# A change to a kernel

A Trainium2 kernel in Tile for eight cores. Each change is traced through the code before it is run; then its result is given, and at the end why.

## The inputs

From the reference program:

~~~python
kernel_name = 'mk_macaron_d1_jaxref_r8_404431'
~~~

The reference program's inputs, by name, type and shape, before any split over the cores:

~~~text
L0_attn_x: bfloat16 [1, 1024, 256]
L0_attn_W_c: bfloat16 [256, 64]
L0_attn_W_cp: bfloat16 [256, 192]
L0_attn_W_qc: bfloat16 [192, 2048]
L0_attn_W_qr: bfloat16 [192, 1024]
L0_attn_W_kc: bfloat16 [64, 2048]
L0_attn_W_kr: bfloat16 [256, 64]
L0_attn_W_v: bfloat16 [64, 2048]
L0_attn_W_o: bfloat16 [2048, 256]
L0_attn_W_idx: bfloat16 [256, 1024]
L0_attn_W_gate: bfloat16 [256, 8]
L0_attn_W_sq: bfloat16 [128, 128]
L0_attn_W_sk: bfloat16 [128, 128]
L0_attn_W_sv: bfloat16 [128, 128]
L0_attn_W_iout: bfloat16 [128, 256]
L0_ffn_gate_w: bfloat16 [8, 256]
L0_ffn_expert_w: bfloat16 [8, 256, 256]
L0_ffn_expert_b: bfloat16 [8, 256]
~~~

## The kernel

This version passes the check below.

~~~python
import numpy as np
import ml_dtypes
import concourse.bass as bass
from concourse import mybir
G = [list(range(8))]
F32, BF, FH = mybir.dt.float32, mybir.dt.bfloat16, mybir.dt.float16
A = mybir.AluOpType
AF = mybir.ActivationFunctionType
AX = mybir.AxisListType
SCALE = 1.0 / np.sqrt(192.0)
NEG = -1.0e30
def input_shard_spec():
    cols = (None, ("core_a", "core_b", "hbm"))
    return {
        "L0_attn_W_qc": cols,
        "L0_attn_W_qr": cols,
        "L0_attn_W_kc": cols,
        "L0_attn_W_v": cols,
        "L0_attn_W_o": (("core_a", "core_b", "hbm"), None),
        "L0_attn_W_idx": cols,
    }
def _as32(a):
    return np.ascontiguousarray(a).view(np.float32)
def _tables():
    inv = 1.0 / 10000.0 ** (np.arange(0, 64, 2).astype(np.float32) / 64)
    fr = np.outer(np.arange(1024, dtype=np.float32), inv)
    cos, sin = np.cos(fr).astype(np.float32), np.sin(fr).astype(np.float32)
    cc = np.concatenate([cos, cos], 1)
    ss = np.concatenate([-sin, sin], 1)
    tab = np.zeros((8, 128, 264), np.float32)
    sel = np.zeros((8, 8, 128), np.float32)
    for r in range(8):
        t = 8 * np.arange(128) + r
        kt = np.zeros((128, 256), np.float16)
        kt[64:, 0:128] = cc[t].T * SCALE
        kt[64:, 128:256] = ss[t].T * SCALE
        tab[r, :, 0:128] = _as32(kt)
        tab[r, :, 128:192] = _as32(np.concatenate([cc[t], ss[t]], 1).astype(np.float16))
        q = 8 * (np.arange(128) % 16) + r
        key = 8 * (np.arange(128) % 16) + np.arange(128) // 16
        mask = np.where(key[None, :] > q[:, None], NEG, 0.0).astype(ml_dtypes.bfloat16)
        tab[r, :, 192:256] = _as32(mask)
        tab[r, :, 256:264] = 128 * np.arange(8)[None, :] + np.arange(128)[:, None]
        sel[r, r, :] = 1.0
    st = np.zeros((128, 128), np.float32)
    st[:, 0:64] = _as32(np.eye(128).astype(ml_dtypes.bfloat16))
    st[:, 64:128] = _as32(np.eye(128).astype(np.float16))
    return tab, sel, st
def kernel(tc, ins, outs):
    nc = tc.nc
    x = ins["L0_attn_x"]
    out = outs[0]
    tab_np, sel_np, st_np = _tables()
    tab_d = nc.inline_tensor(tab_np, name="tabs")
    st_d = nc.inline_tensor(st_np, name="statics")
    sel_d = nc.inline_tensor(sel_np, name="sels")
    with (
        tc.sbuf_pool(name="sb", bufs=1) as sb,
        tc.sbuf_pool(name="wk", bufs=3) as wk,
        tc.psum_pool(name="pa", bufs=1) as pa4,
        tc.psum_pool(name="ps", bufs=2) as ps,
        tc.manual_schedule(),
    ):
        turn = [0]
        def psS():
            turn[0] ^= 1
            k = 1 - turn[0]
            return pa4.tile([128, 1024], F32, name=f"psS{k}", tag=f"S{k}", bufs=1, offset=4096 * k)
        def psY(k, dt=F32):
            return pa4.tile([128, 512 if dt == F32 else 1024], dt, name=f"psY{k}", tag=f"Y{k}", bufs=1, offset=2048 * k)
        def psT(dt=FH):
            return ps.tile([128, 512 if dt == F32 else 1024], dt, name="psT", tag="T", bufs=2)
        def psO(dt=F32):
            return ps.tile([128, 512 if dt == F32 else 1024], dt, name="psO", tag="O", bufs=1)
        def psX(dt=F32):
            return ps.tile([128, 512 if dt == F32 else 1024], dt, name="psX", tag="X", bufs=1)
        nc.scalar.preload_act_table_set("natural_log_exp_and_others")
        we = sb.tile([128, 16, 256], BF, name="we")
        wev = ins["L0_ffn_expert_w"].rearrange("e (h o) d -> o (e h) d", h=2)
        def load_we(eng, j):
            eng.dma_start(out=we[:, 4 * j:4 * j + 4, :], in_=wev[:, 4 * j:4 * j + 4, :])
        xb = sb.tile([128, 256], BF, name="xb")
        xv = x[0].rearrange("(k r) d -> k r d", r=8)
        eb = sb.tile([8, 256], BF, name="eb")
        gw = sb.tile([8, 256], BF, name="gw")
        st = sb.tile([128, 128], F32, name="st")
        load_we(nc.sync, 0)
        nc.scalar.dma_start(out=st[:], in_=st_d[:, :])
        load_we(nc.scalar, 1)
        nc.scalar.dma_start(out=gw[:], in_=ins["L0_ffn_gate_w"][:, :])
        nc.scalar.dma_start(out=eb[:], in_=ins["L0_ffn_expert_b"][:, :])
        pid = nc.sync.partition_id()
        mine = bass.ds(pid, 1)
        nc.sync.dma_start(out=xb[:], in_=xv[:, mine, :].rearrange("k a d -> k (a d)"))
        load_we(nc.sync, 2)
        load_we(nc.sync, 3)
        wqc = sb.tile([96, 2, 2, 128], BF, name="wqc")
        nc.scalar.dma_start(out=wqc[:], in_=ins["L0_attn_W_qc"].rearrange("(c p) (g n) -> p c g n", p=96, g=2))
        wkv = sb.tile([64, 2, 2, 128], BF, name="wkv")
        for j, n in enumerate(("L0_attn_W_kc", "L0_attn_W_v")):
            nc.sync.dma_start(out=wkv[:, j], in_=ins[n].rearrange("p (g n) -> p g n", g=2))
        wqr = sb.tile([96, 2, 2, 64], BF, name="wqr")
        nc.sync.dma_start(out=wqr[:], in_=ins["L0_attn_W_qr"].rearrange("(c p) (g n) -> p c g n", p=96, g=2))
        wo = sb.tile([128, 2, 256], BF, name="wo")
        nc.sync.dma_start(out=wo[:], in_=ins["L0_attn_W_o"].rearrange("(g p) n -> p g n", p=128))
        tab = sb.tile([128, 264], F32, name="tab")
        nc.sync.dma_start(out=tab[:], in_=tab_d[mine].rearrange("a p c -> (a p) c"))
        selm = sb.tile([8, 128], F32, name="selm")
        nc.sync.dma_start(out=selm[:], in_=sel_d[mine].rearrange("a p c -> (a p) c"))
        wz = sb.tile([128, 512], BF, name="wz")
        nc.vector.memset(wz[:], 0.0)
        idb = st[:, 0:64].bitcast(BF)
        idh = st[:, 64:128].bitcast(FH)
        idf = sb.tile([128, 128], F32, name="idf")
        nc.gpsimd.tensor_copy(idf[:], idb)
        wk_in = sb.tile([128, 2, 128], BF, name="wk_in")
        nc.gpsimd.dma_start(out=wk_in[:, :, 0:64], in_=ins["L0_attn_W_c"].rearrange("(c p) n -> p c n", p=128))
        nc.gpsimd.dma_start(out=wk_in[:, :, 64:128], in_=ins["L0_attn_W_kr"].rearrange("(c p) n -> p c n", p=128))
        wcp = sb.tile([128, 2, 192], BF, name="wcp")
        nc.gpsimd.dma_start(out=wcp[:], in_=ins["L0_attn_W_cp"].rearrange("(c p) n -> p c n", p=128))
        wgt = sb.tile([128, 2, 8], BF, name="wgt")
        nc.gpsimd.dma_start(out=wgt[:], in_=ins["L0_attn_W_gate"].rearrange("(c p) n -> p c n", p=128))
        wio = sb.tile([128, 128], BF, name="wio")
        widx = sb.tile([128, 2, 128], BF, name="widx")
        wsss = sb.tile([128, 3, 128], BF, name="wsss")
        def late_loads():
            nc.gpsimd.dma_start(out=wio[:], in_=ins["L0_attn_W_iout"][:, 0:128])
            nc.gpsimd.dma_start(out=widx[:], in_=ins["L0_attn_W_idx"].rearrange("(c p) n -> p c n", p=128))
            for j, n in enumerate(("L0_attn_W_sq", "L0_attn_W_sk", "L0_attn_W_sv")):
                nc.gpsimd.dma_start(out=wsss[:, j, :], in_=ins[n][:, :])
        late_loads()
        tokid = tab[:, 256:264]
        ktab = tab[64:128, 0:128].bitcast(FH)
        qtab = tab[:, 128:192].bitcast(FH)
        qcos, qsin = qtab[:, 0:64], qtab[:, 64:128]
        maskb = tab[:, 192:256].bitcast(BF)
        ones128 = sb.tile([128, 128], BF, name="ones128")
        nc.vector.memset(ones128[:], 1.0)
        onesh = sb.tile([8, 128], FH, name="onesh")
        nc.vector.memset(onesh[:], 1.0)
        epst = sb.tile([128, 1], F32, name="epst")
        nc.vector.memset(epst[:], 1e-5)
        V = sb.tile([128, 8, 65], FH, name="V")
        pw = psO()
        def fill(k, n=512, to=None):
            to = pw[:, 0:n] if to is None else to
            for _ in range(k):
                nc.tensor.matmul(to, lhsT=wz[:, 0:128], rhs=wz[:, 0:to.shape[-1]], start=True, stop=True)
        fill(5)
        fill(1, 256)
        def ln_stats(src, n, act=True):
            stats = sb.tile([128, 6], F32, name=f"stats{n}")
            nc.vector.bn_stats(out=stats[:], in_=src)
            mv = sb.tile([128, 2], F32, name=f"mv{n}")
            nc.vector.bn_aggr(out=mv[:], in_=stats[:])
            rstd = sb.tile([128, 1], F32, name=f"rstd{n}")
            if act:
                ln_act(mv, rstd)
            return mv, rstd
        def ln_act(mv, rstd):
            nc.scalar.activation(out=rstd[:], in_=mv[:, 1:2], func=AF.Ln, bias=epst[:])
            nc.scalar.activation(out=rstd[:], in_=rstd[:], func=AF.Exp, scale=-0.5)
        def ln_apply(dst, src, mv, rstd):
            nc.vector.tensor_scalar(out=dst, in0=src, scalar1=mv[:, 0:1], scalar2=rstd[:],
                                    op0=A.subtract, op1=A.mult)
        def tr2(src, n, dt=FH):
            p = psT(dt)
            for c in range(2):
                nc.tensor.transpose(p[:, c * 128:(c + 1) * 128], src[:, c * 128:(c + 1) * 128],
                                    idh if dt == FH else idb)
            t = sb.tile([128, 2, 128], dt, name=f"tr{n}")
            nc.vector.tensor_copy(t[:].rearrange("p c t -> p (c t)"), p[:, 0:256])
            return t
        def gating(L, r, n):
            m8 = sb.tile([128, 8], F32, name=f"m8{n}")
            nc.vector.max(out=m8[:], in_=L)
            nm = sb.tile([128, 1], F32, name=f"nm{n}")
            nc.vector.tensor_scalar(out=nm[:], in0=m8[:, 0:1], scalar1=r, scalar2=-1.0, op0=A.mult, op1=A.mult)
            E = sb.tile([128, 8], F32, name=f"E{n}")
            nc.scalar.activation(out=E[:], in_=L, func=AF.Exp, bias=nm[:], scale=r)
            def rest():
                wm = sb.tile([128, 8], F32, name=f"wm{n}")
                den = sb.tile([128, 1], F32, name=f"den{n}")
                nc.vector.scalar_tensor_tensor(out=wm[:], in0=L, scalar=m8[:, 1:2], in1=E[:],
                                               op0=A.is_ge, op1=A.mult, accum_out=den[:])
                nc.vector.reciprocal(out=den[:], in_=den[:])
                w = sb.tile([128, 8], F32, name=f"w{n}")
                nc.vector.tensor_scalar(out=w[:], in0=wm[:], scalar1=den[:], scalar2=0.5, op0=A.mult, op1=A.mult)
                return w
            return rest
        class Moe:
            def __init__(self, n):
                self.n = n
                self.ys = {}
                self.t = sb.tile([128, 8, 256], FH, name=f"moet{n}")
                self.acc = None
            def accum(self):
                if self.acc is None:
                    self.acc = psO()
                return self.acc
            def src(self, e):
                if e in self.ys and e >= 4:
                    return self.ys[e][:, 0:256]
                if e < 4 and e not in self.ys:
                    self.ys[e] = psY(e)
                b = e % 4 if 4 not in self.ys else e % 6
                return self.ys[b][:, 256 * (e // 4):256 * (e // 4) + 256]
            def dense(self, es, xT):
                for e in es:
                    for c in range(2):
                        nc.tensor.matmul(self.src(e), lhsT=xT[:, c, :], rhs=weT[:, c, 256 * e:256 * e + 256],
                                         start=(c == 0), stop=(c == 1))
            def wh(self, w):
                self.whs = sb.tile([128, 8], FH, name=f"wh{self.n}")
                nc.vector.tensor_copy(self.whs[:], w[:])
            def whT_mm(self, p=None):
                self.whp = psX(FH) if p is None else p
                nc.tensor.transpose(self.whp[0:8, 0:128], self.whs[:], idh)
            def whT_cp(self):
                self.whTs = sb.tile([8, 128], FH, name=f"whT{self.n}")
                nc.vector.tensor_copy(self.whTs[:], self.whp[0:8, 0:128])
            def whT(self):
                self.whT_mm()
                self.whT_cp()
            def bias(self, start, stop=False):
                nc.tensor.matmul(self.accum()[:, 0:256], lhsT=self.whTs[:], rhs=eb[:], start=start, stop=stop)
            def evac(self, es, w):
                for e in es:
                    if e % 2 == 0:
                        nc.vector.tensor_scalar(out=self.t[:, e, :], in0=self.src(e), scalar1=w[:, e:e + 1],
                                                scalar2=None, op0=A.mult)
                    else:
                        nc.scalar.activation(out=self.t[:, e, :], in_=self.src(e), func=AF.Copy, scale=w[:, e:e + 1])
            def sum(self, es, last=False):
                for e in es:
                    nc.tensor.matmul(self.accum()[:, 0:256], lhsT=idh, rhs=self.t[:, e, :], start=False, stop=last)
        weT = sb.tile([128, 2, 2048], BF, name="weT")
        def tr_we(j, ps2):
            for c in range(2):
                for b in range(4):
                    nc.tensor.transpose(ps2[c][:, b * 128:(b + 1) * 128], we[:, 4 * j + b, c * 128:(c + 1) * 128], idb)
        def cp_we(j, c, ps2):
            if c == 0:
                nc.vector.tensor_copy(weT[:, 0, j * 512:(j + 1) * 512], ps2[0][:, 0:512])
            else:
                nc.scalar.copy(out=weT[:, 1, j * 512:(j + 1) * 512], in_=ps2[1][:, 0:512])
        t0 = (psT(BF), psT(BF))
        tr_we(0, t0)
        cp_we(0, 0, t0)
        cp_we(0, 1, t0)
        gwp = psX(BF)
        for c in range(2):
            nc.tensor.transpose(gwp[:, c * 8:(c + 1) * 8], gw[:, c * 128:(c + 1) * 128], idb[0:8, 0:8])
        gwT = sb.tile([128, 2, 8], BF, name="gwT")
        nc.vector.tensor_copy(gwT[:].rearrange("p c t -> p (c t)"), gwp[:, 0:16])
        mv1, r1 = ln_stats(xb[:], "1")
        xT0 = sb.tile([128, 2, 128], BF, name="xT0")
        px = psO(BF)
        for c in range(2):
            nc.tensor.transpose(px[:, c * 128:(c + 1) * 128], xb[:, c * 128:(c + 1) * 128], idb)
        nc.vector.tensor_copy(xT0[:].rearrange("p c t -> p (c t)"), px[:, 0:256])
        lg = psX()
        for c in range(2):
            nc.tensor.matmul(lg[:, 0:8], lhsT=ones128[:], rhs=gwT[:, c, :], start=(c == 0), stop=(c == 1))
        t1 = (psY(2, BF), psY(3, BF))
        tr_we(1, t1)
        for c in range(2):
            nc.tensor.matmul(lg[:, 8:16], lhsT=xT0[:, c, :], rhs=gwT[:, c, :], start=(c == 0), stop=(c == 1))
        lgs = sb.tile([128, 8], F32, name="lgs")
        nc.vector.tensor_copy(lgs[:], lg[:, 0:8])
        nmu = sb.tile([128, 1], F32, name="nmu")
        nc.vector.tensor_scalar(out=nmu[:], in0=mv1[:, 0:1], scalar1=-1.0, scalar2=None, op0=A.mult)
        L1 = sb.tile([128, 8], F32, name="L1")
        nc.vector.scalar_tensor_tensor(out=L1[:], in0=lgs[:], scalar=nmu[:], in1=lg[:, 8:16],
                                       op0=A.mult, op1=A.add)
        xh1 = sb.tile([128, 256], FH, name="xh1")
        ln_apply(xh1[:], xb[:], mv1, r1)
        cp_we(1, 1, t1)
        px = psO(FH)
        for c in range(2):
            nc.tensor.transpose(px[:, c * 128:(c + 1) * 128], xh1[:, c * 128:(c + 1) * 128], idh)
        gate1 = gating(L1[:], r1[:], "1")
        xT1 = sb.tile([128, 2, 128], FH, name="xT1")
        nc.vector.tensor_copy(xT1[:].rearrange("p c t -> p (c t)"), px[:, 0:256])
        cp_we(1, 0, t1)
        t2 = (psT(BF), psT(BF))
        tr_we(2, t2)
        m1 = Moe("1")
        m1.dense((0, 1), xT1)
        w1 = gate1()
        t3 = (psX(BF), psO(BF))
        tr_we(3, t3)
        cp_we(2, 1, t2)
        cp_we(2, 0, t2)
        m1.dense((2, 3), xT1)
        cp_we(3, 1, t3)
        m1.evac((0, 1), w1)
        cp_we(3, 0, t3)
        p = psT(BF)
        for g in range(2):
            for c in range(2):
                nc.tensor.transpose(p[:, (g * 2 + c) * 96:(g * 2 + c + 1) * 96], wqc[:, c, g, :], idb[0:96, 0:96])
        for g in range(2):
            for j in range(2):
                nc.tensor.transpose(p[:, 384 + (g * 2 + j) * 64:384 + (g * 2 + j + 1) * 64], wkv[:, j, g, :],
                                    idb[0:64, 0:64])
        wT = sb.tile([128, 768], BF, name="wT")
        m1.dense((4, 5), xT1)
        m1.evac((2, 3), w1)
        m1.wh(w1)
        nc.vector.tensor_copy(wT[:, 0:640], p[:, 0:640])
        QWm = sb.tile([96, 2, 2, 128], FH, name="QWm")
        for c in range(2):
            nc.gpsimd.tensor_copy(
                QWm[:, c, :, 64:128].rearrange("p h (two j) -> p h two j", two=2),
                wqr[:, c].rearrange("p h (j two) -> p h two j", two=2))
        nc.tensor.matmul(m1.accum()[:, 0:256], lhsT=idb, rhs=xb[:], start=True, stop=False)
        m1.sum((0, 1))
        m1.dense((6, 7), xT1)
        m1.whT_mm()
        m1.evac((4, 5), w1)
        pq0 = psT(F32)
        for g in range(2):
            for c in range(2):
                nc.tensor.matmul(pq0[0:96, (c * 2 + g) * 64:(c * 2 + g + 1) * 64],
                                 lhsT=wT[:, (g * 2 + c) * 96:(g * 2 + c + 1) * 96],
                                 rhs=wT[:, 384 + g * 128:384 + g * 128 + 64], start=True, stop=True)
        m1.sum((2, 3, 4, 5))
        m1.evac((6, 7), w1)
        m1.whT_cp()
        m1.sum((6, 7))
        m1.bias(False, True)
        x1p = m1.acc[:, 0:256]
        p = psT(BF)
        nc.tensor.transpose(p[:, 0:128], wio[:], idb)
        nc.scalar.copy(out=QWm[:, :, :, 0:64], in_=pq0[0:96, 0:256].rearrange("p (c h n) -> p c h n", c=2, h=2))
        Mm = sb.tile([128, 256], FH, name="Mm")
        Nr = sb.tile([128, 256], FH, name="Nr")
        MA = sb.tile([128, 8, 256], FH, name="MA")
        pm = psY(0)
        pn = psY(1)
        for g in range(2):
            nc.tensor.matmul(pm[64 * g:64 * g + 64, 0:256], lhsT=wT[:, 384 + g * 128 + 64:384 + g * 128 + 128],
                             rhs=wo[:, g, :], start=True, stop=True)
        mv2, r2 = ln_stats(x1p, "2", act=False)
        x1 = sb.tile([128, 256], F32, name="x1")
        nc.scalar.copy(out=x1[:], in_=x1p)
        ln_act(mv2, r2)
        nc.scalar.copy(out=wT[:, 640:768], in_=p[:, 0:128])
        nc.scalar.activation(out=Mm[:], in_=pm[:, 0:256], func=AF.Copy, scale=float(1.0 / SCALE))
        for g in range(2):
            nc.tensor.matmul(pn[:, 0:256], lhsT=wT[:, 640:768], rhs=wo[:, g, :], start=(g == 0), stop=(g == 1))
        fill(3, to=psY(2))
        wkx = sb.tile([128, 2, 192], BF, name="wkx")
        nc.gpsimd.tensor_copy(wkx[:, :, 0:64], wk_in[:, :, 0:64])
        wkr = wk_in[:, :, 64:128].rearrange("p c (j two) -> p c two j", two=2)
        nc.gpsimd.tensor_copy(wkx[:, :, 64:128].rearrange("p c (two j) -> p c two j", two=2), wkr)
        for u in range(2):
            nc.gpsimd.tensor_copy(wkx[:, :, 128 + 32 * u:160 + 32 * u], wkr[:, :, 1 - u, :])
        wg32 = sb.tile([128, 2, 8], F32, name="wg32")
        nc.gpsimd.tensor_copy(wg32[:], wgt[:])
        nc.gpsimd.memset(V[:, :, 64:65], 1.0)
        QW = sb.tile([96, 8, 512], FH, name="QW")
        with tc.collective(replica_groups=G, shared_outs=[QW[:]], sems=1, stream="w") as cc:
            (recv,) = cc.sems
            inc = cc.remote_dma_broadcast_einops(QW[:], QWm[:].rearrange("p c h n -> p (c h n)"),
                                                 remote_sem=recv, repeat="R p f -> S p R f")
            cc.wait_inc(recv, inc, acquire=[QW[:]])
        xh2 = sb.tile([128, 256], FH, name="xh2")
        ln_apply(xh2[:], x1[:], mv2, r2)
        xT2 = tr2(xh2, "x2")
        pk = psX()
        pkr = psT(F32)
        for c in range(2):
            nc.tensor.matmul(pkr[64:128, 0:128], lhsT=wkx[:, c, 64:128], rhs=xT2[:, c, :], start=(c == 0), stop=(c == 1))
        for c in range(2):
            nc.tensor.matmul(pkr[64:128, 128:256], lhsT=wkx[:, c, 128:192], rhs=xT2[:, c, :],
                             start=(c == 0), stop=(c == 1))
        for c in range(2):
            nc.tensor.matmul(pk[0:64, 0:128], lhsT=wkx[:, c, 0:64], rhs=xT2[:, c, :], start=(c == 0), stop=(c == 1))
        pc = psT(F32)
        cpT = sb.tile([96, 2, 128], FH, name="cpT")
        for m in range(2):
            for c in range(2):
                nc.tensor.matmul(pc[0:96, m * 128:(m + 1) * 128], lhsT=wcp[:, c, m * 96:(m + 1) * 96],
                                 rhs=xT2[:, c, :], start=(c == 0), stop=(c == 1))
        kT = sb.tile([128, 128], FH, name="kT")
        kt1 = sb.tile([128, 2, 128], F32, name="kt1")
        nc.scalar.activation(out=kT[0:64, :], in_=pk[0:64, 0:128], func=AF.Copy, scale=float(SCALE))
        nc.vector.tensor_tensor(out=kt1[64:128].rearrange("p a t -> p (a t)"), in0=pkr[64:128, 0:256], in1=ktab,
                                op=A.mult)
        nc.vector.tensor_tensor(out=kT[64:128, :], in0=kt1[64:128, 0, :], in1=kt1[64:128, 1, :], op=A.add)
        nc.scalar.copy(out=Nr[:], in_=pn[:, 0:256])
        nc.scalar.copy(out=cpT[:].rearrange("p c t -> p (c t)"), in_=pc[0:96, 0:256])
        KA = sb.tile([128, 8, 128], FH, name="KA")
        with tc.collective(replica_groups=G, shared_outs=[KA[:]], sems=1, stream="k") as cc:
            (recv,) = cc.sems
            inc = cc.remote_dma_broadcast_einops(KA[:], kT[:], remote_sem=recv, repeat="R p f -> S p R f")
            cc.wait_inc(recv, inc, acquire=[KA[:]])
        with tc.collective(replica_groups=G, shared_outs=[MA[:]], sems=1, stream="m") as cc:
            (recv,) = cc.sems
            inc = cc.remote_dma_broadcast_einops(MA[:], Mm[:], remote_sem=recv, repeat="R p f -> S p R f")
            cc.wait_inc(recv, inc, acquire=[MA[:]])
        xh32 = sb.tile([128, 256], F32, name="xh32")
        xT32 = sb.tile([128, 2, 128], F32, name="xT32")
        gT = sb.tile([8, 128], F32, name="gT")
        GA = sb.tile([8, 8, 128], F32, name="GA")
        XA = sb.tile([128, 8, 256], FH, name="XA")
        gp = {}
        def gates1():
            gp[0] = p = psX(F32)
            for c in range(2):
                nc.tensor.transpose(p[:, c * 128:(c + 1) * 128], xh32[:, c * 128:(c + 1) * 128], idf[:])
        def gates2():
            nc.scalar.copy(out=xT32[:].rearrange("p c t -> p (c t)"), in_=gp[0][:, 0:256])
        def gates3():
            gp[1] = pg = psX()
            for c in range(2):
                nc.tensor.matmul(pg[0:8, 0:128], lhsT=wg32[:, c, :], rhs=xT32[:, c, :], start=(c == 0), stop=(c == 1))
        def gates4():
            nc.scalar.copy(out=gT[:], in_=gp[1][0:8, 0:128])
            with tc.collective(replica_groups=G, shared_outs=[GA[:], XA[:]], sems=1, stream="x") as cc:
                (recv,) = cc.sems
                inc = cc.remote_dma_broadcast_einops(GA[:], gT[:], remote_sem=recv, repeat="R p f -> S p R f")
                inc += cc.remote_dma_broadcast_einops(XA[:], xh2[:], remote_sem=recv, repeat="R p f -> S p R f")
                cc.wait_inc(recv, inc, acquire=[GA[:], XA[:]])
        qT = sb.tile([128, 2, 8, 8, 16], FH, name="qT")
        QWv = QW[:].rearrange("p R (c g f) -> p c g R f", c=2, g=2)
        PQ = {}
        QT = {}
        def q_mm(g, s):
            PQ[g, s] = psY(2 * g + s)
            for c in range(2):
                nc.tensor.matmul(PQ[g, s][:], lhsT=cpT[:, c, :], rhs=QWv[:, c, g, 4 * s:4 * s + 4, :],
                                 start=(c == 0), stop=(c == 1))
        def q_evac(g, s):
            QT[g, s] = qtok = wk.tile([128, 4, 128], FH, name="qtok", bufs=4)
            nc.scalar.copy(out=qtok[:].rearrange("p h n -> p (h n)"), in_=PQ[g, s][:])
        def q_rope(g, s):
            qv = QT[g, s][:, :, 64:128]
            t1 = wk.tile([128, 4, 64], FH, name="qt1")
            t2 = wk.tile([128, 4, 64], FH, name="qt2")
            nc.vector.tensor_tensor(out=t1[:], in0=qv, in1=qcos.unsqueeze(1).to_broadcast([128, 4, 64]), op=A.mult)
            for u in range(2):
                nc.vector.tensor_tensor(
                    out=t2[:, :, 32 * u:32 * u + 32], in0=qv[:, :, 32 * (1 - u):32 * (1 - u) + 32],
                    in1=qsin[:, 32 * u:32 * u + 32].unsqueeze(1).to_broadcast([128, 4, 32]), op=A.mult)
            nc.vector.tensor_tensor(out=qv, in0=t1[:], in1=t2[:], op=A.add)
        def q_tr(g, s):
            QT[g, s, "p"] = pt = psT()
            for h in range(4):
                nc.tensor.transpose(pt[:, h * 128:(h + 1) * 128], QT[g, s][:, h, :], idh)
        def q_cp(g, s, eng):
            src = QT[g, s, "p"][:, 0:512].rearrange("p (h i q) -> p h i q", h=4, i=8)
            dst = qT[:, g, :, 4 * s:4 * s + 4, :].rearrange("p i h q -> p h i q")
            if eng == "v":
                nc.vector.tensor_copy(dst, src)
            else:
                nc.scalar.copy(out=dst, in_=src)
        KR = sb.tile([64, 8, 8, 16], FH, name="KR")
        nc.gpsimd.tensor_copy(KR[:], KA[0:64].rearrange("p R (i k) -> p i R k", k=16))
        def values():
            pv = psX(FH)
            for i in range(8):
                nc.tensor.transpose(pv[:, i * 64:(i + 1) * 64], KR[:, i].rearrange("p R k -> p (R k)"), idh[0:64, 0:64])
            nc.scalar.copy(out=V[:, :, 0:64], in_=pv[:, 0:512].rearrange("p (i d) -> p i d", i=8))
        flat = GA[:].rearrange("p R k -> p (R k)")
        C = {}
        def d0():
            C["t8"] = t8 = sb.tile([8, 8], F32, name="t8")
            nc.vector.max(out=t8[:], in_=flat)
        def d1():
            ti = sb.tile([8, 8], mybir.dt.uint32, name="ti")
            nc.vector.max_index(out=ti[:], in_max=C["t8"][:], in_values=flat)
            C["tf"] = tf = sb.tile([8, 8], F32, name="tf")
            nc.vector.tensor_copy(tf[:], ti[:])
        def p1():
            C["pi"] = pi = psX()
            nc.tensor.matmul(pi[:, 0:8], lhsT=selm[:], rhs=C["tf"][:], start=True, stop=True)
        def d2():
            C["tib"] = tib = sb.tile([128, 8], F32, name="tib")
            nc.vector.tensor_copy(tib[:], C["pi"][:, 0:8])
            C["oh"] = oh = sb.tile([128, 8, 8], FH, name="oh")
            nc.vector.tensor_tensor(out=oh[:], in0=tokid.unsqueeze(2).to_broadcast([128, 8, 8]),
                                    in1=tib[:].unsqueeze(1).to_broadcast([128, 8, 8]), op=A.is_equal)
        def p2():
            C["px"] = px = psX()
            for c in range(2):
                for R in range(8):
                    nc.tensor.matmul(px[:, c * 8:c * 8 + 8], lhsT=XA[:, R, c * 128:(c + 1) * 128],
                                     rhs=C["oh"][:, R, :], start=(R == 0), stop=(R == 7))
        def d3():
            C["xsT"] = xsT = sb.tile([128, 2, 8], FH, name="xsT")
            nc.vector.tensor_copy(xsT[:].rearrange("p c k -> p (c k)"), C["px"][:, 0:16])
        def p3():
            C["p2"] = p2 = psX()
            for c in range(2):
                nc.tensor.matmul(p2[:, 0:8], lhsT=widx[:, c, :], rhs=C["xsT"][:, c, :], start=(c == 0), stop=(c == 1))
        def d4():
            C["selT"] = selT = sb.tile([128, 8], FH, name="selT")
            nc.vector.tensor_copy(selT[:], C["p2"][:, 0:8])
        def p4():
            C["p3"] = p3 = psX()
            for j in range(2):
                nc.tensor.matmul(p3[:, 8 * j:8 * j + 8], lhsT=wsss[:, j, :], rhs=C["selT"][:], start=True, stop=True)
            nc.tensor.matmul(p3[0:8, 128:256], lhsT=C["selT"][:], rhs=wsss[:, 2, :], start=True, stop=True)
        def d5():
            C["sqk"] = sqk = sb.tile([128, 16], FH, name="sqk")
            nc.vector.tensor_copy(sqk[:], C["p3"][:, 0:16])
            C["sv"] = sv = sb.tile([8, 128], FH, name="sv")
            nc.vector.tensor_copy(sv[:], C["p3"][0:8, 128:256])
        def p5():
            C["p4"] = p4 = psX()
            nc.tensor.matmul(p4[0:8, 0:8], lhsT=C["sqk"][:, 0:8], rhs=C["sqk"][:, 8:16], start=True, stop=True)
        def d6():
            isd = float(1.0 / np.sqrt(128.0))
            smx = sb.tile([8, 1], F32, name="smx")
            nc.vector.tensor_reduce(out=smx[:], in_=C["p4"][0:8, 0:8], axis=AX.X, op=A.max, negate=True)
            nc.vector.tensor_scalar(out=smx[:], in0=smx[:], scalar1=isd, scalar2=None, op0=A.mult)
            C["sP"] = sP = sb.tile([8, 8], FH, name="sP")
            C["sl"] = sl = sb.tile([8, 1], F32, name="sl")
            nc.scalar.activation(out=sP[:], in_=C["p4"][0:8, 0:8], func=AF.Exp, bias=smx[:], scale=isd,
                                 accum_out=sl[:])
        def d7():
            sl = C["sl"]
            nc.vector.reciprocal(out=sl[:], in_=sl[:])
            C["slb"] = slb = sb.tile([8, 1], FH, name="slb")
            nc.vector.tensor_scalar(out=slb[:], in0=sl[:], scalar1=0.125, scalar2=None, op0=A.mult)
        def p7():
            C["p5"] = p5 = psX()
            nc.tensor.matmul(p5[0:8, 0:1], lhsT=C["sP"][:], rhs=C["slb"][:], start=True, stop=True)
        def d8():
            C["su"] = su = sb.tile([8, 1], FH, name="su")
            nc.vector.tensor_copy(su[:], C["p5"][0:8, 0:1])
        def p8():
            C["p6"] = p6 = psX()
            nc.tensor.matmul(p6[:, 0:1], lhsT=C["sv"][:], rhs=C["su"][:], start=True, stop=True)
        def d9():
            C["sbT"] = sbT = sb.tile([128, 1], FH, name="sbT")
            nc.vector.tensor_copy(sbT[:], C["p6"][:, 0:1])
        def p9():
            C["p7"] = p7 = psX()
            nc.tensor.matmul(p7[0:1, 0:256], lhsT=C["sbT"][:], rhs=Nr[:], start=True, stop=True)
        CA = sb.tile([8, 256], FH, name="CA")
        def d10():
            cR = sb.tile([1, 256], FH, name="cR")
            nc.scalar.copy(out=cR[:], in_=C["p7"][0:1, 0:256])
            with tc.collective(replica_groups=G, shared_outs=[CA[:]], sems=1, stream="c") as cc:
                (recv,) = cc.sems
                inc = cc.remote_dma_broadcast_einops(CA[:], cR[:], remote_sem=recv, repeat="R p f -> S (R p) f")
                cc.wait_inc(recv, inc, acquire=[CA[:]])
        DS = [d0, d1, d2, d3, d4, d5, d6, d7, d8, d9, d10]
        PS = [None, p1, p2, p3, p4, p5, None, p7, p8, p9, None]
        KAv = KA[:].rearrange("p R (i k) -> p i R k", k=16)
        OT = sb.tile([128, 8, 8, 16], FH, name="OT")
        PO = psO()
        units = [(7, (0,)), (6, (0,)), (7, (1,)), (6, (1,)), (5, (0,)), (5, (1,)), (4, (0,)), (4, (1,)),
                 (3, (0, 1)), (2, (0, 1)), (1, (0, 1)), (0, (0, 1))]
        S, P, NM, PTP, PTS = {}, {}, {}, {}, {}
        def st_qk(u):
            i, gs = units[u]
            S[u] = s = psS()
            nb = (i + 4) // 4
            for g in gs:
                o = 512 * g if len(gs) == 2 else 0
                lq = qT[:, g, i].rearrange("p h q -> p (h q)")
                for b in range(nb):
                    hi = min(4 * b + 4, i + 1)
                    nc.tensor.matmul(s[:, o + 512 * b:o + 128 * hi], lhsT=lq, rhs=KAv[:, 4 * b:hi],
                                     start=True, stop=(b != nb - 1))
                nc.tensor.matmul(s[:, o + 128 * i:o + 128 * i + 128], lhsT=idb, rhs=maskb, start=False, stop=True)
        def st_max(u):
            i, gs = units[u]
            nk = 128 * (i + 1)
            NM[u] = nm = wk.tile([128, 2], F32, name="nmx")
            if len(gs) == 2:
                nc.vector.tensor_reduce(out=nm[:], in_=S[u][:].rearrange("p (g k) -> p g k", g=2)[:, :, 0:nk],
                                        axis=AX.X, op=A.max, negate=True)
            else:
                nc.vector.tensor_reduce(out=nm[:, 0:1], in_=S[u][:, 0:nk], axis=AX.X, op=A.max, negate=True)
        def st_exp(u):
            i, gs = units[u]
            nk = 128 * (i + 1)
            P[u] = pp = wk.tile([128, 1024], FH, name="P")
            for n, g in enumerate(gs):
                o = 512 * n
                nc.scalar.activation(out=pp[:, o:o + nk], in_=S[u][:, o:o + nk], func=AF.Exp, bias=NM[u][:, n:n + 1])
        def st_tr(u):
            i, gs = units[u]
            nk = 128 * (i + 1)
            PTP[u] = pt = psT()
            for n in range(len(gs)):
                for j in range(i + 1):
                    nc.tensor.transpose(pt[:, n * nk + j * 128:n * nk + (j + 1) * 128],
                                        P[u][:, 512 * n + j * 128:512 * n + (j + 1) * 128], idh)
        def st_pt(u):
            i, gs = units[u]
            w = 128 * (i + 1) * len(gs)
            PTS[u] = PT = wk.tile([128, 1024], FH, name="PT")
            if u in (9, 10, 11):
                nc.vector.tensor_copy(PT[:, 0:w], PTP[u][:, 0:w])
            else:
                nc.scalar.copy(out=PT[:, 0:w], in_=PTP[u][:, 0:w])
        def st_pv(u):
            i, gs = units[u]
            nk = 128 * (i + 1)
            po = PO[:, 256 * (i % 2):256 * (i % 2) + 256]
            for n, g in enumerate(gs):
                for j in range(i + 1):
                    nc.tensor.matmul(po[:, 128 * g:128 * g + 65], lhsT=PTS[u][:, n * nk + j * 128:n * nk + (j + 1) * 128],
                                     rhs=V[:, j, :], start=(j == 0), stop=(j == i))
        OS = {}
        NRM = {3: 6, 7: 4, 9: 2, 11: 0}
        def norm(u):
            if u not in NRM:
                return
            pov = PO[:].rearrange("p (a d) -> p a d", a=4)
            rl = wk.tile([128, 4], F32, name="rl")
            nc.vector.reciprocal(out=rl[:], in_=pov[:, :, 64])
            OS[u] = osb = wk.tile([128, 4, 64], FH, name="osb")
            nc.vector.tensor_tensor(out=osb[:], in0=pov[:, :, 0:64],
                                    in1=rl[:].unsqueeze(2).to_broadcast([128, 4, 64]), op=A.mult)
        def norm2(u):
            if u not in NRM:
                return
            pot = psT()
            for a in range(2):
                nc.tensor.transpose(pot[:, 128 * a:128 * a + 128],
                                    OS[u][:, 2 * a:2 * a + 2, :].rearrange("p g d -> p (g d)"), idh)
            i0 = NRM[u]
            nc.scalar.copy(out=OT[:, :, i0:i0 + 2, :],
                           in_=pot[:, 0:256].rearrange("p (i h q) -> p h i q", i=2, h=8))
        SCHED = {(1, 0): 0, (2, 0): 1, (3, 0): 2, (4, 0): 3, (4, 1): 4, (5, 0): 5, (5, 1): 6,
                 (6, 1): 7, (7, 0): 8, (7, 1): 9, (8, 0): 10}
        def dve_part(u, slot):
            k = SCHED.get((u, slot))
            if k is not None:
                DS[k]()
        def pe_part(u, slot):
            k = SCHED.get((u, slot))
            if k is not None and PS[k]:
                PS[k]()
        n = len(units)
        fill(2, to=psY(1))
        q_mm(0, 0)
        q_evac(0, 0)
        q_mm(0, 1)
        q_evac(0, 1)
        ln_apply(xh32[:], x1[:], mv2, r2)
        gates1()
        q_mm(1, 0)
        gates2()
        q_rope(0, 0)
        q_evac(1, 0)
        q_tr(0, 0)
        q_mm(1, 1)
        q_cp(0, 0, "s")
        q_rope(0, 1)
        q_evac(1, 1)
        q_tr(0, 1)
        gates3()
        q_cp(0, 1, "v")
        st_qk(0)
        gates4()
        q_rope(1, 0)
        q_tr(1, 0)
        st_qk(1)
        st_max(0)
        x1h = sb.tile([128, 2, 256], BF, name="x1h")
        nc.gpsimd.tensor_copy(x1h[:, 0, :], x1[:])
        nc.gpsimd.tensor_tensor(out=x1h[:, 1, :], in0=x1[:], in1=x1h[:, 0, :], op=A.subtract)
        st_exp(0)
        q_cp(1, 0, "s")
        q_rope(1, 1)
        st_max(1)
        q_tr(1, 1)
        values()
        q_cp(1, 1, "s")
        for u in range(n):
            if u + 1 < n:
                st_exp(u + 1)
            if u + 2 < n:
                st_qk(u + 2)
            pe_part(u - 1, 1)
            st_tr(u)
            if u >= 2:
                norm(u - 2)
            dve_part(u, 0)
            if u + 2 < n:
                st_max(u + 2)
            if u >= 1:
                st_pv(u - 1)
            pe_part(u, 0)
            st_pt(u)
            dve_part(u, 1)
            if u >= 2:
                norm2(u - 2)
        st_pv(n - 1)
        pout = psX()
        for k in range(2):
            nc.tensor.matmul(pout[:, 0:256], lhsT=idb, rhs=x1h[:, k, :], start=(k == 0), stop=False)
        nc.tensor.matmul(pout[:, 0:256], lhsT=onesh[:], rhs=CA[:], start=False, stop=False)
        norm(n - 2)
        norm2(n - 2)
        norm(n - 1)
        norm2(n - 1)
        for R in range(8):
            nc.tensor.matmul(pout[:, 0:256], lhsT=OT[:, R].rearrange("p i q -> p (i q)"), rhs=MA[:, R, :],
                             start=False, stop=(R == 7))
        x2p = pout[:, 0:256]
        fill(3, to=psY(0))
        mv3, r3 = ln_stats(x2p, "3", act=False)
        x2 = sb.tile([128, 256], F32, name="x2")
        nc.scalar.copy(out=x2[:], in_=x2p)
        ln_act(mv3, r3)
        xh3 = sb.tile([128, 256], FH, name="xh3")
        ln_apply(xh3[:], x2[:], mv3, r3)
        xT3 = tr2(xh3, "x3")
        lg2 = psT(F32)
        for c in range(2):
            nc.tensor.matmul(lg2[:, 0:8], lhsT=xT3[:, c, :], rhs=gwT[:, c, :], start=(c == 0), stop=(c == 1))
        m2 = Moe("2")
        m2.ys[4] = psT(F32)
        m2.dense((0, 1, 2, 3, 4), xT3)
        nm3 = sb.tile([128, 1], F32, name="nm3")
        nc.vector.tensor_reduce(out=nm3[:], in_=lg2[:, 0:8], axis=AX.X, op=A.max, negate=True)
        m83 = sb.tile([128, 8], F32, name="m83")
        nc.vector.max(out=m83[:], in_=lg2[:, 0:8])
        E3 = sb.tile([128, 8], F32, name="E3")
        nc.scalar.activation(out=E3[:], in_=lg2[:, 0:8], func=AF.Exp, bias=nm3[:])
        w2 = sb.tile([128, 8], F32, name="w2")
        den2 = sb.tile([128, 1], F32, name="den2")
        nc.vector.scalar_tensor_tensor(out=w2[:], in0=lg2[:, 0:8], scalar=m83[:, 1:2], in1=E3[:],
                                       op0=A.is_ge, op1=A.mult, accum_out=den2[:])
        m2.ys[5] = psX()
        m2.dense((5,), xT3)
        m2.evac((0, 1), w2)
        m2.wh(w2)
        m2.evac((2, 3), w2)
        m2.dense((6, 7), xT3)
        m2.whT_mm(psT(FH))
        m2.whT_cp()
        m2.evac((4, 5), w2)
        m2.bias(True)
        m2.sum((0, 1, 2, 3))
        m2.evac((6, 7), w2)
        m2.sum((4, 5))
        nc.vector.reciprocal(out=den2[:], in_=den2[:])
        rd2 = sb.tile([128, 1], F32, name="rd2")
        nc.vector.tensor_scalar(out=rd2[:], in0=den2[:], scalar1=0.5, scalar2=None, op0=A.mult)
        m2.sum((6,))
        m2.sum((7,), True)
        yo = sb.tile([128, 256], BF, name="yo")
        nc.vector.scalar_tensor_tensor(out=yo[:], in0=m2.acc[:, 0:256], scalar=rd2[:], in1=x2[:],
                                       op0=A.mult, op1=A.add)
        ov = out[0].rearrange("(k r) d -> k r d", r=8)
        YA = sb.tile([128, 8, 256], BF, name="YA")
        halves = [slice(0, 64), slice(64, 128)]
        with tc.collective(replica_groups=G, shared_outs=[YA[h] for h in halves], sems=2, stream="y") as cc:
            incs = [cc.remote_dma_broadcast_einops(YA[h], yo[h], remote_sem=sem, repeat="R p f -> S p R f")
                    for h, sem in zip(halves, cc.sems)]
            for h, sem, inc in zip(halves, cc.sems, incs):
                cc.wait_inc(sem, inc, acquire=[YA[h]])
        for h, eng in zip(halves, (nc.sync, nc.scalar)):
            eng.dma_start(out=ov[h], in_=YA[h])
~~~

## The check

Each version is built for the chip and then run in the instruction-level simulator with its race detector on. The run must end, and the outputs must be finite and agree with the reference within bounds. A version can fail by a data race, a semaphore race, a deadlock, NaN or inf, wrong values, a read of memory that it has not written, or a refusal by the build. The simulator fills memory that was never written with NaN and refuses most reads of bytes that still belong to an earlier tile. Tile gives a tile its slot at its first write; tiles of one tag take their slots in the order in which the code first writes them, while other ready work may be reordered; a deadlock over slots is found when the kernel is built.

## Change 1, to the kernel above

~~~diff
--- before.py
+++ after.py
@@ -338,7 +338,7 @@
         Nr = sb.tile([128, 256], FH, name="Nr")
         MA = sb.tile([128, 8, 256], FH, name="MA")
         pm = psY(0)
-        pn = psY(1)
+        pn = psY(3)
         for g in range(2):
             nc.tensor.matmul(pm[64 * g:64 * g + 64, 0:256], lhsT=wT[:, 384 + g * 128 + 64:384 + g * 128 + 128],
                              rhs=wo[:, g, :], start=True, stop=True)
@@ -348,9 +348,7 @@
         ln_act(mv2, r2)
         nc.scalar.copy(out=wT[:, 640:768], in_=p[:, 0:128])
         nc.scalar.activation(out=Mm[:], in_=pm[:, 0:256], func=AF.Copy, scale=float(1.0 / SCALE))
-        for g in range(2):
-            nc.tensor.matmul(pn[:, 0:256], lhsT=wT[:, 640:768], rhs=wo[:, g, :], start=(g == 0), stop=(g == 1))
-        fill(3, to=psY(2))
+        fill(4, to=psY(2))
         wkx = sb.tile([128, 2, 192], BF, name="wkx")
         nc.gpsimd.tensor_copy(wkx[:, :, 0:64], wk_in[:, :, 0:64])
         wkr = wk_in[:, :, 64:128].rearrange("p c (j two) -> p c two j", two=2)
@@ -384,14 +382,16 @@
             for c in range(2):
                 nc.tensor.matmul(pc[0:96, m * 128:(m + 1) * 128], lhsT=wcp[:, c, m * 96:(m + 1) * 96],
                                  rhs=xT2[:, c, :], start=(c == 0), stop=(c == 1))
+        for g in range(2):
+            nc.tensor.matmul(pn[:, 0:256], lhsT=wT[:, 640:768], rhs=wo[:, g, :], start=(g == 0), stop=(g == 1))
         kT = sb.tile([128, 128], FH, name="kT")
         kt1 = sb.tile([128, 2, 128], F32, name="kt1")
         nc.scalar.activation(out=kT[0:64, :], in_=pk[0:64, 0:128], func=AF.Copy, scale=float(SCALE))
         nc.vector.tensor_tensor(out=kt1[64:128].rearrange("p a t -> p (a t)"), in0=pkr[64:128, 0:256], in1=ktab,
                                 op=A.mult)
         nc.vector.tensor_tensor(out=kT[64:128, :], in0=kt1[64:128, 0, :], in1=kt1[64:128, 1, :], op=A.add)
+        nc.scalar.copy(out=cpT[:].rearrange("p c t -> p (c t)"), in_=pc[0:96, 0:256])
         nc.scalar.copy(out=Nr[:], in_=pn[:, 0:256])
-        nc.scalar.copy(out=cpT[:].rearrange("p c t -> p (c t)"), in_=pc[0:96, 0:256])
         KA = sb.tile([128, 8, 128], FH, name="KA")
         with tc.collective(replica_groups=G, shared_outs=[KA[:]], sems=1, stream="k") as cc:
             (recv,) = cc.sems
@@ -554,15 +554,18 @@
         KAv = KA[:].rearrange("p R (i k) -> p i R k", k=16)
         OT = sb.tile([128, 8, 8, 16], FH, name="OT")
         PO = psO()
-        units = [(7, (0,)), (6, (0,)), (7, (1,)), (6, (1,)), (5, (0,)), (5, (1,)), (4, (0,)), (4, (1,)),
-                 (3, (0, 1)), (2, (0, 1)), (1, (0, 1)), (0, (0, 1))]
+        units = [[(7, 0, 0)], [(6, 0, 0)], [(5, 0, 0)], [(7, 1, 0)], [(6, 1, 0)], [(5, 1, 0)], [(4, 0, 0)], [(4, 1, 0)],
+                 [(2, 0, 0), (2, 1, 512), (0, 0, 384), (0, 1, 896)], [(3, 0, 0), (3, 1, 512)], [(1, 0, 0), (1, 1, 512)]]
+        slot = {}
+        for grp in ((5, 6, 7), (0, 2, 4), (1, 3)):
+            for k, i in enumerate(grp):
+                slot[i] = 144 * k
+        NRM = {5: (5, 1, 3), 8: (0, 2, 3), 10: (1, 2, 2)}
         S, P, NM, PTP, PTS = {}, {}, {}, {}, {}
         def st_qk(u):
-            i, gs = units[u]
             S[u] = s = psS()
-            nb = (i + 4) // 4
-            for g in gs:
-                o = 512 * g if len(gs) == 2 else 0
+            for i, g, o in units[u]:
+                nb = (i + 4) // 4
                 lq = qT[:, g, i].rearrange("p h q -> p (h q)")
                 for b in range(nb):
                     hi = min(4 * b + 4, i + 1)
@@ -570,66 +573,64 @@
                                      start=True, stop=(b != nb - 1))
                 nc.tensor.matmul(s[:, o + 128 * i:o + 128 * i + 128], lhsT=idb, rhs=maskb, start=False, stop=True)
         def st_max(u):
-            i, gs = units[u]
-            nk = 128 * (i + 1)
-            NM[u] = nm = wk.tile([128, 2], F32, name="nmx")
-            if len(gs) == 2:
-                nc.vector.tensor_reduce(out=nm[:], in_=S[u][:].rearrange("p (g k) -> p g k", g=2)[:, :, 0:nk],
+            NM[u] = nm = wk.tile([128, 4], F32, name="nmx")
+            bl = units[u]
+            if len(bl) == 1:
+                nc.vector.tensor_reduce(out=nm[:, 0:1], in_=S[u][:, 0:128 * bl[0][0] + 128], axis=AX.X, op=A.max,
+                                        negate=True)
+            for k in range(0, len(bl) if len(bl) > 1 else 0, 2):
+                i, g, o = bl[k]
+                nc.vector.tensor_reduce(out=nm[:, k:k + 2],
+                                        in_=S[u][:].rearrange("p (g k) -> p g k", g=2)[:, :, o:o + 128 * (i + 1)],
                                         axis=AX.X, op=A.max, negate=True)
-            else:
-                nc.vector.tensor_reduce(out=nm[:, 0:1], in_=S[u][:, 0:nk], axis=AX.X, op=A.max, negate=True)
         def st_exp(u):
-            i, gs = units[u]
-            nk = 128 * (i + 1)
             P[u] = pp = wk.tile([128, 1024], FH, name="P")
-            for n, g in enumerate(gs):
-                o = 512 * n
-                nc.scalar.activation(out=pp[:, o:o + nk], in_=S[u][:, o:o + nk], func=AF.Exp, bias=NM[u][:, n:n + 1])
+            for k, (i, g, o) in enumerate(units[u]):
+                w = 128 * (i + 1)
+                nc.scalar.activation(out=pp[:, o:o + w], in_=S[u][:, o:o + w], func=AF.Exp, bias=NM[u][:, k:k + 1])
         def st_tr(u):
-            i, gs = units[u]
-            nk = 128 * (i + 1)
             PTP[u] = pt = psT()
-            for n in range(len(gs)):
+            n = 0
+            for i, g, o in units[u]:
                 for j in range(i + 1):
-                    nc.tensor.transpose(pt[:, n * nk + j * 128:n * nk + (j + 1) * 128],
-                                        P[u][:, 512 * n + j * 128:512 * n + (j + 1) * 128], idh)
+                    nc.tensor.transpose(pt[:, n:n + 128], P[u][:, o + j * 128:o + (j + 1) * 128], idh)
+                    n += 128
         def st_pt(u):
-            i, gs = units[u]
-            w = 128 * (i + 1) * len(gs)
+            w = sum(128 * (i + 1) for i, g, o in units[u])
             PTS[u] = PT = wk.tile([128, 1024], FH, name="PT")
-            if u in (9, 10, 11):
+            if u in (9, 10):
                 nc.vector.tensor_copy(PT[:, 0:w], PTP[u][:, 0:w])
             else:
                 nc.scalar.copy(out=PT[:, 0:w], in_=PTP[u][:, 0:w])
         def st_pv(u):
-            i, gs = units[u]
-            nk = 128 * (i + 1)
-            po = PO[:, 256 * (i % 2):256 * (i % 2) + 256]
-            for n, g in enumerate(gs):
+            n = 0
+            for i, g, o in units[u]:
+                c = slot[i] + 72 * g
                 for j in range(i + 1):
-                    nc.tensor.matmul(po[:, 128 * g:128 * g + 65], lhsT=PTS[u][:, n * nk + j * 128:n * nk + (j + 1) * 128],
-                                     rhs=V[:, j, :], start=(j == 0), stop=(j == i))
+                    nc.tensor.matmul(PO[:, c:c + 65], lhsT=PTS[u][:, n:n + 128], rhs=V[:, j, :],
+                                     start=(j == 0), stop=(j == i))
+                    n += 128
         OS = {}
-        NRM = {3: 6, 7: 4, 9: 2, 11: 0}
         def norm(u):
             if u not in NRM:
                 return
-            pov = PO[:].rearrange("p (a d) -> p a d", a=4)
-            rl = wk.tile([128, 4], F32, name="rl")
-            nc.vector.reciprocal(out=rl[:], in_=pov[:, :, 64])
-            OS[u] = osb = wk.tile([128, 4, 64], FH, name="osb")
-            nc.vector.tensor_tensor(out=osb[:], in0=pov[:, :, 0:64],
-                                    in1=rl[:].unsqueeze(2).to_broadcast([128, 4, 64]), op=A.mult)
+            m = 2 * NRM[u][2]
+            pov = PO[:, 0:72 * m].rearrange("p (a d) -> p a d", a=m)
+            rl = wk.tile([128, 6], F32, name="rl")
+            nc.vector.reciprocal(out=rl[:, 0:m], in_=pov[:, :, 64])
+            OS[u] = osb = wk.tile([128, 6, 64], FH, name="osb")
+            nc.vector.tensor_tensor(out=osb[:, 0:m], in0=pov[:, :, 0:64],
+                                    in1=rl[:, 0:m].unsqueeze(2).to_broadcast([128, m, 64]), op=A.mult)
         def norm2(u):
             if u not in NRM:
                 return
+            i0, step, m = NRM[u]
             pot = psT()
-            for a in range(2):
+            for a in range(m):
                 nc.tensor.transpose(pot[:, 128 * a:128 * a + 128],
                                     OS[u][:, 2 * a:2 * a + 2, :].rearrange("p g d -> p (g d)"), idh)
-            i0 = NRM[u]
-            nc.scalar.copy(out=OT[:, :, i0:i0 + 2, :],
-                           in_=pot[:, 0:256].rearrange("p (i h q) -> p h i q", i=2, h=8))
+            nc.scalar.copy(out=OT[:, :, i0:i0 + step * (m - 1) + 1:step, :],
+                           in_=pot[:, 0:128 * m].rearrange("p (i h q) -> p h i q", i=m, h=8))
         SCHED = {(1, 0): 0, (2, 0): 1, (3, 0): 2, (4, 0): 3, (4, 1): 4, (5, 0): 5, (5, 1): 6,
                  (6, 1): 7, (7, 0): 8, (7, 1): 9, (8, 0): 10}
         def dve_part(u, slot):
@@ -658,9 +659,9 @@
         q_rope(0, 1)
         q_evac(1, 1)
         q_tr(0, 1)
-        gates3()
         q_cp(0, 1, "v")
         st_qk(0)
+        gates3()
         gates4()
         q_rope(1, 0)
         q_tr(1, 0)
@@ -671,14 +672,15 @@
         nc.gpsimd.tensor_tensor(out=x1h[:, 1, :], in0=x1[:], in1=x1h[:, 0, :], op=A.subtract)
         st_exp(0)
         q_cp(1, 0, "s")
+        st_max(1)
         q_rope(1, 1)
-        st_max(1)
+        values()
         q_tr(1, 1)
-        values()
-        q_cp(1, 1, "s")
         for u in range(n):
             if u + 1 < n:
                 st_exp(u + 1)
+            if u == 0:
+                q_cp(1, 1, "s")
             if u + 2 < n:
                 st_qk(u + 2)
             pe_part(u - 1, 1)
@@ -700,8 +702,6 @@
         for k in range(2):
             nc.tensor.matmul(pout[:, 0:256], lhsT=idb, rhs=x1h[:, k, :], start=(k == 0), stop=False)
         nc.tensor.matmul(pout[:, 0:256], lhsT=onesh[:], rhs=CA[:], start=False, stop=False)
-        norm(n - 2)
-        norm2(n - 2)
         norm(n - 1)
         norm2(n - 1)
         for R in range(8):
@@ -739,12 +739,11 @@
         m2.evac((2, 3), w2)
         m2.dense((6, 7), xT3)
         m2.whT_mm(psT(FH))
+        m2.evac((4, 5), w2)
         m2.whT_cp()
-        m2.evac((4, 5), w2)
         m2.bias(True)
-        m2.sum((0, 1, 2, 3))
+        m2.sum((0, 1, 2, 3, 4, 5))
         m2.evac((6, 7), w2)
-        m2.sum((4, 5))
         nc.vector.reciprocal(out=den2[:], in_=den2[:])
         rd2 = sb.tile([128, 1], F32, name="rd2")
         nc.vector.tensor_scalar(out=rd2[:], in0=den2[:], scalar1=0.5, scalar2=None, op0=A.mult)
~~~

### Trace

1. Hunks in order:
   - `pn` goes from tag Y1 (bytes 2048 up) to Y3 (6144 up). Its two matmuls move behind those of `pc`. The fill on Y2 goes from 3 to 4. The `cpT` copy now precedes the `Nr` copy.
   - `units` becomes 11 lists of (i, g, o). A `slot` dict gives PO columns at pitch 72, and `NRM` holds (i0, step, m). All `st_*`, `norm` and `norm2` are rewritten; `nmx`, `rl` and `osb` are wider.
   - `gates3` moves behind `st_qk(0)`, `st_max(1)` before `q_rope(1,1)`, `values` before `q_tr(1,1)`, and `q_cp(1,1)` into trip 0.
   - `norm(n - 2)` and `norm2(n - 2)` are removed.
   - Second MoE: `evac((4, 5))` goes before `whT_cp`; sums 0..5 are merged before `evac((6, 7))`.

2. `pn` in Y3. The earlier Y3 tile is `m1.ys[3]`, holding experts 3 and 7. Its last read is in `m1.evac((6, 7), w1)`, printed before `pn`'s first write. The next Y3 tile is `PQ[1,1]`, first written in `q_mm(1, 1)`, long after `nc.scalar.copy(out=Nr[:], in_=pn...)`. Y1 passes from `ys[1]` to the fill tile and then to `PQ[0,1]`. The matmuls' operands are `wT[:, 640:768]`, copied by ScalarE earlier, and `wo`. `Nr` is first used in `p9`. The swap of two ScalarE copies touches separate tiles.

3. Do the scores stay inside S? Unit 0, (7,0,0): nb=2, columns 0:512 with stop True, 512:1024 with stop False, mask at 896:1024. Unit 2, (5,0,0): 0:512 and 512:768, mask 640:768. Unit 8: (2,0,0) writes 0:384, mask 256:384; (2,1,512) writes 512:896, mask 768:896; (0,0,384) writes 384:512, mask on the same columns; (0,1,896) writes 896:1024. No output crosses a bank.

4. Does the start=True of (0,0,384) harm (2,0,0) in the same bank? The Trainium skill's PSUM page says first_mm clears the bits over the bank but not the data. The mask matmul of (2,0,0) has already been issued, and TensorE matmuls complete in program order, so nothing of that group is left to add. The mask of (0,0) then finds bits set by its own first matmul and accumulates.

5. Row maxima of unit 8: k=0 reads `[:, :, 0:384]` into nm 0:2, k=2 reads `[:, :, 384:512]` into nm 2:4. `st_exp` takes column k for block k: 0 is (2,0), 1 is (2,1), 2 is (0,0), 3 is (0,1). These agree. Single units use column 0. Unit 10 reads only 0:256 of each half, which its matmuls wrote.

6. Transposes: unit 8 has 3+3+1+1 = 8 blocks, unit 9 has 8, unit 10 has 4. Eight make 1024 fp16 columns, exactly one bank of `psT`. `st_pt` copies the same width, and `st_pv` walks n in the same order, so the probabilities meet the right i, g and V block j.

7. PO columns: slots 5,6,7 at 0,144,288; 0,2,4 likewise; 1,3 at 0,144. The largest end is 288+72+65 = 425, within 512. `PO[:, 0:432]` with a=6 gives d=72; a=4 gives 288. Reads cover 0:65 of each group, all written; the gap 65:72 is never read.

8. Are PO slots overwritten before being normalised? Trip u runs `norm(u-2)`, then `st_pv(u-1)`. Units 0..5 are accumulated by trip 6; trip 7 runs norm(5) and then pv(6), which writes column 288. Units 6, 7 and 8 are accumulated in trips 7, 8 and 9; trip 10 runs norm(8) and then pv(9). pv(10) follows the loop, then `norm(n - 1)` is norm(10). With the 11 units here, the removed call would be for unit 9, which is absent from `NRM`. Tile orders VectorE reads against TensorE writes in that bank.

9. `norm2`: 5:8:1 is 5,6,7; 0:5:2 is 0,2,4; 1:4:2 is 1,3. These match the slot order, and all eight i of `OT` are written before the final matmuls. Three transposes use 384 columns of `pot`. The output has three free dims, with a strided slice inside the tile. The names `slot` in `dve_part` and `pe_part` are parameters and do not replace the dict.

10. Prologue, for missing data or a cycle:
    - TensorE: `st_qk(0)`, `gates3`, `q_tr(1,0)`, `st_qk(1)`, `values`, `q_tr(1,1)`, `st_qk(2)`.
    - ScalarE: gT copy, `st_exp(0)`, `q_cp(1,0)`, V copy, `st_exp(1)`, `q_cp(1,1)`.
    - VectorE: `q_rope(1,0)`, max 0, max 1, `q_rope(1,1)`.
    - Units 0, 1 and 2 are g=0, so only `q_cp(0, *)` must precede them. The first g=1 unit is 3, queried in trip 1, after `q_cp(1, 1)` in trip 0.
    - Every wait points backward in the code.

11. Slots there: `gates3` takes X after `gates2` read it; `values` takes X after the gT copy. `q_tr(1,1)` needs the T slot freed by `q_cp(0,1)`, and `st_tr(0)` the one freed by `q_cp(1,0)`. S1 covers Y2 and Y3, both read by `q_evac` before `st_qk(1)`. In the loop, `st_qk(u+2)` reuses the S of unit u, after `st_exp(u)`.

12. `SCHED` ends at (8,0), and trip 8 exists. `d9` runs in trip 7 and p9 at the head of trip 8 through `pe_part(u - 1, 1)`, before `d10`. `pout` takes X after `d10` has read p7.

13. Second MoE tail: the `whT_mm` tile takes the T slot of `lg2`, last read when `w2` is formed; `ys[4]` holds the other until `evac((4, 5))`. `bias(True)` still opens the group, sums 0..5 follow their evacuations, and sums 6 and 7 follow theirs. Evacuating 6 and 7 needs `dense((6, 7))` and `w2`.

14. Space: `osb` grows by 256 bytes per buffer, and `rl` and `nmx` by a few. Operand kinds are as the engines allow: one PSUM input in `norm`, and 4-byte or transpose writes to PSUM.

15. The riskiest new access is the reuse of PO columns by pv(6) and pv(9); `norm(u - 2)` standing before `st_pv(u - 1)` closes it. Next is `qT` for g=1, closed by `if u == 0: q_cp(1, 1, "s")`. No fault was found; the remaining doubt is the stepped slice in `OT`. The forecast is a pass.

Verdict before the run: it passes the check (chance of passing: 90 in 100).

### Result

The version passed the check.

## Why change 1 passed

A near version deadlocked:

~~~text
concourse.bass_interp.DeadlockException: Deadlock detected!
Tile psY3_456 (needed by I-457, InstMatmult from kernel.py::433) is waiting for a slot of tag 'Y3' of pool 'pa' (bufs=1); all of that tag's slots are held by psY3_338.
If the tiles on a line above must be live at the same time, raise bufs= for their tag or give some of them another tag.
If tiles on the same bytes must be live at the same time, give one of them other bytes, for example with offset= or a larger ring window.
Core 0, ins I-458, InstMatmult from kernel.py::433 deadlocked waiting for instruction I-457, InstMatmult from kernel.py::433 to start in instruction I-458
[cut]
~~~

From that version to this one:

~~~diff
--- before.py
+++ after.py
@@ -392,4 +392,5 @@
         nc.vector.tensor_tensor(out=kT[64:128, :], in0=kt1[64:128, 0, :], in1=kt1[64:128, 1, :], op=A.add)
         nc.scalar.copy(out=cpT[:].rearrange("p c t -> p (c t)"), in_=pc[0:96, 0:256])
+        nc.scalar.copy(out=Nr[:], in_=pn[:, 0:256])
         KA = sb.tile([128, 8, 128], FH, name="KA")
         with tc.collective(replica_groups=G, shared_outs=[KA[:]], sems=1, stream="k") as cc:
@@ -681,5 +682,4 @@
             if u == 0:
                 q_cp(1, 1, "s")
-                nc.scalar.copy(out=Nr[:], in_=pn[:, 0:256])
             if u + 2 < n:
                 st_qk(u + 2)
~~~

The most fragile point is the PSUM slot that `pn` now takes. `pn = psY(3)` puts it in tag Y3, which has `bufs=1`, and the next Y3 tile is `PQ[1, 1]`, made in `q_mm(1, 1)`. That tile gets the slot only after the last reader of `pn`. The reader is `nc.scalar.copy(out=Nr[:], in_=pn[:, 0:256])`, kept beside the `cpT` copy, before the attention prologue, so the slot is free in time.

The near version shows what this placement prevents. There the same copy stood in trip 0, behind `q_cp(1, 1, "s")`. `q_mm(1, 1)` would then wait for that copy, while on ScalarE the copy stood behind `q_evac(1, 1)`, which reads what `q_mm(1, 1)` writes. The message says `psY3_456`, needed by matmult I-457, waits for Y3 while `psY3_338` holds it. Counted from the hunk that starts at line 392, `kernel.py::433` is the matmul in `q_mm`, so `psY3_456` is `PQ[1, 1]`; the Y3 tile made just before it is `pn`, so the holder `psY3_338` is `pn`.

The deciding rule, one slot per tag held until its tile's last access, comes from the message and from `bufs=1` in `psY`. The cycle closes because the copy keeps its place on ScalarE behind `q_evac(1, 1)`: the two versions differ only in where this copy stands, and the deadlock is gone once it stands earlier.

The new PO layout is kept safe by `norm(u - 2)` standing before `st_pv(u - 1)`.

On a chip. No chip run of this version is shown, and a pass in the simulator leaves that open.

The trace in hindsight. The forecast was right. Step 2 decided it: it traced Y3 from `m1.ys[3]` through `pn` to `PQ[1,1]` and named the `Nr` copy as the read that comes first. Step 10 adds that the prologue's waits point backward. Recounted: PO's end 288+72+65 = 425, eight blocks of 128 filling 1024 columns, norm(5) in trip 7 before pv(6), and the slices 5:8, 0:5:2 and 1:4:2 all hold. Step 15 ranks the PO reuse and `qT` as riskiest and leaves out the Y3 hand-over, which the near version shows to be the tight one. Its open doubt, the stepped slice in `OT`, is settled for the build and simulator by the pass.

To carry over. When a PSUM tile moves to another tag with `bufs=1`, find that tag's next tile and check that the moved tile's last read precedes the next tile's first write in the code, and does not stand on its engine behind an instruction that needs that write.
